# A change to a kernel

A Trainium2 kernel in raw Bass. Each change is traced through the code before it is run; then its result is given, and at the end why.

## The inputs

The reference program's inputs, by name, type and shape:

~~~text
x: float32 [6250, 96]
src: int32 [200000]
dst: int32 [200000]
edge_attr_17: float32 [200000, 17]
edge_attr_32: float32 [200000, 32]
L0_gnn_W: float32 [96, 96]
L0_gnn_b: float32 [96]
L1_gnn_mW1: float32 [128, 96]
L1_gnn_mb1: float32 [96]
L1_gnn_mW2: float32 [96, 96]
L1_gnn_mb2: float32 [96]
L1_gnn_gW1: float32 [128, 96]
L1_gnn_gb1: float32 [96]
L1_gnn_gW2: float32 [96, 1]
L1_gnn_gb2: float32 [1]
L1_gnn_uW1: float32 [192, 96]
L1_gnn_ub1: float32 [96]
L1_gnn_uW2: float32 [96, 96]
L1_gnn_ub2: float32 [96]
L1_gnn_ln_g: float32 [96]
L1_gnn_ln_b: float32 [96]
L2_gnn_W1: float32 [96, 17]
L2_gnn_b1: float32 [96]
L2_gnn_W2: float32 [96, 96]
L2_gnn_b2: float32 [96]
L2_gnn_Ws: float32 [96, 96]
L2_gnn_bs: float32 [96]
L2_gnn_Wn: float32 [96, 96]
L2_gnn_bn: float32 [96]
L3_gnn_W_in: float32 [96, 96]
L3_gnn_b_in: float32 [96]
L3_gnn_gcn_W: float32 [3, 96, 96]
L3_gnn_gcn_b: float32 [3, 96]
L3_gnn_W_out: float32 [96, 96]
L3_gnn_b_out: float32 [96]
~~~

## The kernel

This version passes the check below. Parts that the changes do not touch are left out, as marked.

~~~python
import numpy as np
import concourse.bass as bass
from concourse import mybir
from contextlib import ExitStack
F32 = mybir.dt.float32
I32 = mybir.dt.int32
BF16 = mybir.dt.bfloat16
F16 = mybir.dt.float16
ALU = mybir.AluOpType
ACT = mybir.ActivationFunctionType
AX = mybir.AxisListType
SP, PE, DVE, POOL, ACTE = (mybir.EngineType.SP, mybir.EngineType.PE, mybir.EngineType.DVE,
                           mybir.EngineType.Pool, mybir.EngineType.Activation)
P = 128
N, D, E = 6250, 96, 200000
EA, EB = 32, 17
NB = -(-N // P)
NP = NB * P
FULL = N // P
REST = N - FULL * P
SC = 16
COLS = -(-(-(-E // P)) // SC) * SC
# ... lines 23 to 26 left out
G = 4
GPI = 6
TILES = (E + NB * (P - 1)) // P
Q = -(-TILES // G)
T = Q * G
PIECES = 5
CP = 80
PIECE = E // PIECES
COPIES = 2 * PIECES + 2
assert E % PIECES == 0 and PIECE % CP == 0 and Q % GPI > 0
KB = EB + 1
assert EA * G == P
# ... lines 39 to 60 stand in the diff
TT = -(-(T2 + 64) // P) * P
KC = -(-T2 // (4 * P)) * 4
TP = KC * P
OCN = 8
OC = COLS // OCN
HEAVY = 1024
HV = SN // HEAVY
# ... lines 68 to 76 stand in the diff
EPS = 1e-5
class Signal:
    def __init__(self, ctx, nc, name):
        self.sem = ctx.enter_context(nc.semaphore(name))
# ... lines 81 to 85 left out
def turns(eng, stages, n=Q, unroll=GPI):
    def place(i, s, lag):
        q = i * unroll + (s - lag)
        if isinstance(i, int) and not 0 <= q < n:
            return None
        return q, i if s >= lag else i - 1, (s - lag) % unroll
    def turn(i):
        for s in range(unroll):
            for work, *lags in stages:
                places = [place(i, s, lag) for lag in lags]
                if len(places) > 1 and any(places):
                    work(*places)
                elif places[0]:
                    work(*places[0])
    turn(0)
    with eng.Fori(1, n // unroll) as i:
        turn(i)
    turn(n // unroll)
    turn(n // unroll + 1)
def wait_past(eng, sem, base, q):
    if isinstance(q, int) and q <= 0:
        return
    eng.wait_ge(sem, base + q)
def graph_kernel(nc, x_in, src_in, dst_in, e17, e32, w):
    out_h = w["out"]
    top = ExitStack()
    with top:
        def sem(name):
            return Signal(top, nc, name)
        def sbuf(name, shape, dt=F32, ctx=top):
            return ctx.enter_context(nc.sbuf_tensor(name, shape, dt))
# ... lines 117 to 120 left out
        tab2_h = nc.dram_tensor("node_rows_wide", (NP, 2 * D), F32, kind="Internal").ap()
        tab_v = tab_h.rearrange("(b p) d -> p b d", p=P)
        tab2_v = tab2_h.rearrange("(b p) d -> p b d", p=P)
# ... lines 124 to 130 stand in the diff
        disorder = sbuf("disorder", [1, 1], I32)
        rdeg = sbuf("rdeg", [P, NB])
        dinv = sbuf("dinv", [P, NB])
        iota = sbuf("iota", [P, P])
# ... lines 135 to 142 left out
        zeros = sbuf("zeros", [P, ZR * EA])
# ... lines 144 to 163 left out
        heavy_to = sbuf("heavy_to", [P, HV])
# ... lines 165 to 173 left out
        lane_all = sbuf("lane_all", [P, T], F32, mid)
        loaded = sem("loaded")
        made = sem("made")
# ... lines 177 to 181 left out
        tables_in = sem("tables_in")
# ... lines 183 to 246 left out
        ends_hot = sem("ends_hot")
        block_mm = sem("block_mm")
        sent = sem("sent")
        ends_out = sem("ends_out")
        ends_in = sem("ends_in")
        emptied = sem("emptied")
        nothing = sem("nothing")
        panel_kept = sem("panel_kept")
# ... lines 255 to 260 stand in the diff
        rows_split = sem("rows_split")
        pair_done = sem("pair_done")
        pair_kept = [sem(f"pair_kept{k}") for k in range(2)]
# ... lines 264 to 269 left out
        def dyn(start, n):
            return bass.ds(start, n)
        sort_ctx = ExitStack()
        with sort_ctx:
            def tmp(name, shape, dt=F32):
                return sbuf(name, shape, dt, sort_ctx)
# ... lines 276 to 288 left out
            count = tmp("count", [P, NB])
# ... lines 290 to 294 left out
            total = tmp("total", [P, NB])
            HC = SC // 2
# ... lines 297 to 304 left out
            with nc.Block("sort") as block:
                @block.sync
                def _(sp):
                    sp.wait_ge(vec.sem, 3)
                    for t, a in ((dst_i, dst_in), (src_i, src_in)):
                        lanes = a[0:(P - 1) * COLS].rearrange("(p j) -> p j", j=COLS)
# ... lines 311 to 357 left out
                def _(g):
                    g.iota(iota[:, :], [[1, P]], base=0, channel_multiplier=0,
                           allow_small_or_imprecise_dtypes=True).then_inc(made.sem, 1)
                    g.iota(pos[:, :], [[1, COLS]], base=1, channel_multiplier=COLS,
                           allow_small_or_imprecise_dtypes=True).then_inc(made.sem, 1)
# ... lines 363 to 366 left out
                    g.affine_select(out=ident[:, :], in_=ident[:, :], compare_op=ALU.not_equal, fill=1.0,
                                    base=0, pattern=[[-1, P]], channel_multiplier=1).then_inc(made.sem, 1)
                    g.affine_select(out=before[:, :], in_=before[:, :], compare_op=ALU.is_gt, fill=0.0,
                                    base=0, pattern=[[1, P]], channel_multiplier=-1).then_inc(made.sem, 1)
                MADE = 7
# ... lines 372 to 413 left out
            with nc.Block("arrange") as block:
# ... lines 415 to 455 left out
                def _(v):
                    with v.If(is_unsorted(DVE)):
# ... lines 458 to 489 left out
                        def body(i, k):
                            cols = dyn(i * SC + k * HC, HC)
# ... lines 492 to 524 left out
        ADJ_MADE = 10
        adj_ctx = ExitStack()
        with adj_ctx:
            def tmp(name, shape, dt=F32):
                return sbuf(name, shape, dt, adj_ctx)
            spare = h1[:, :, :].rearrange("p a b -> p (a b)")
# ... lines 531 to 563 stand in the diff
                part_tile = accT[32:33, 0:TP].bitcast(I32)
                part_at = stmp("part_at", [P, KC], I32)
                run_i = stmp("run_i", [P, 4, HV], I32)
# ... lines 567 to 574 left out
                row_no = stmp("row_no", [NB, 2])
                cnt = stmp("cnt", [NB, NW])
                til_i = stmp("til_i", [NB, NW], I32)
                til = stmp("til", [NB, NW])
# ... lines 579 to 592 stand in the diff
                ps_n = ctx.enter_context(nc.psum_tensor("ps_tiles", [P, 2, 512], F32))
                block = ctx.enter_context(nc.Block("keys"))
                m0, v0 = MADE, vec.n
# ... lines 596 to 602 stand in the diff
                    g.iota(row_no[:, 0:1], [[0, 1]], base=0, channel_multiplier=1,
                           allow_small_or_imprecise_dtypes=True).then_inc(made.sem, 1)
                    g.wait_ge(made.sem, m0 + 5)
                    g.affine_select(out=before2[:, :], in_=before2[:, :], compare_op=ALU.is_gt, fill=0.0,
                                    base=0, pattern=[[1, NB]], channel_multiplier=-1).then_inc(made.sem, 1)
                    g.iota(tile_no, [[1, T]], base=0, channel_multiplier=0,
                           allow_small_or_imprecise_dtypes=True).then_inc(made.sem, 1)
# ... lines 610 to 616 stand in the diff
                    for w_no in range(NW + 1):
                        g.indirect_dma_start(
                            out=starts_h, out_offset=bass.IndirectOffsetOnAxis(ap=put_at[:, w_no:w_no + 1], axis=0),
                            in_=info[:, w_no, :], in_offset=None).then_inc(starts_put.sem, 16)
# ... lines 621 to 627 left out
                def step(v, ins):
                    ins.then_inc(sorted_step.sem, 1)
                    sorted_step.n += 1
                def settle(v):
                    v.wait_ge(sorted_step.sem, sorted_step.n)
                def link(v, ins):
                    step(v, ins)
                    settle(v)
# ... lines 636 to 660 left out
                def count_chunk(v, c):
                    cols = slice(c * OC, (c + 1) * OC)
                    if c:
# ... lines 664 to 680 stand in the diff
                        v.tensor_copy(totals[:, k:k + 1], totals[:, k:k + 1]).then_inc(prefix_go.sem, 1)
                        v.wait_ge(prefixed.sem, k + 1)
                        link(v, v.tensor_copy(prefix[:, 2 * k:2 * k + 2], ps_p[0:NB, 2 * k:2 * k + 2]))
# ... lines 684 to 693 left out
                    link(v, v.tensor_scalar(first_i[:, :], first_i[:, :], LOG_P, None, ALU.logical_shift_right))
                    step(v, v.tensor_copy(til[:, :], til_i[:, :]))
                    link(v, v.tensor_copy(cnt[:, :], first_i[:, :]))
# ... lines 697 to 707 stand in the diff
                    step(v, v.tensor_tensor(til_place[:, 0:NW], til_end[:, :], til[:, :], ALU.subtract))
                    link(v, v.tensor_tensor(til_place[:, NW:NW + 1], prefix[:, 3:4], row_no[:, 0:1], ALU.add))
# ... lines 710 to 735 stand in the diff
                    link(v, v.tensor_copy(tiles_f, tiles_i))
                    for end, size, start in ((t_end, tiles_f, t_start), (e_end, total, e_start)):
                        link(v, v.tensor_tensor_scan(end, ones_b, size, 0.0, ALU.mult, ALU.add))
# ... lines 739 to 749 left out
                def take_nodes(v, half):
                    v.wait_ge(tables_in.sem, 2 + half)
# ... lines 752 to 758 left out
                def take_rows(v, half):
                    v.wait_ge(tables_in.sem, 4 + half)
# ... lines 761 to 790 left out
                def take_heavy(v, cur):
                    runs = keys[cur].rearrange("p (k e) -> p k e", k=HV)
                    first, last = runs[:, :, 0], runs[:, :, HEAVY - 1]
                    bits = keys_i[cur].rearrange("p (k e) -> p k e", k=HV)[:, :, 0]
                    real, same, other = (run_f[:, k, :] for k in range(3))
                    step(v, v.tensor_scalar(real, first, 1.0, None, ALU.is_lt))
# ... lines 797 to 803 stand in the diff
                    link(v, v.tensor_tensor(same, same, real, ALU.mult))
                    step(v, v.tensor_tensor(run_i[:, 0, :], run_i[:, 0, :], run_i[:, 1, :], ALU.bitwise_or))
                    step(v, v.tensor_tensor(run_i[:, 2, :], run_i[:, 2, :], run_i[:, 3, :], ALU.bitwise_or))
# ... lines 807 to 810 left out
                    for k in range(HV):
                        step(v, v.tensor_scalar(runs[:, k, :], runs[:, k, :], other[:, k:k + 1], same[:, k:k + 1],
                                                ALU.mult, ALU.add))
# ... lines 814 to 819 stand in the diff
                    v.wait_ge(made.sem, m0 + 1)
                    link(v, v.tensor_scalar(lane_gray[:, :], lane_no[:, :], 1, None, ALU.logical_shift_right))
# ... lines 822 to 827 left out
                    link(v, v.tensor_scalar(sign[:, :], sign_i[:, :], -2.0, 1.0, ALU.mult, ALU.add))
                    step(v, v.memset(keys[0][:, COLS:SN], 1.0))
                    key, piece = keys_i[0][:, 0:COLS], keys_i[1][:, 0:COLS]
# ... lines 831 to 844 stand in the diff
                    count_chunk(v, 0)
                    cur = 0
# ... lines 847 to 865 left out
                        if k == LOG_SN + 1:
                            describe_tiles(v)
# ... lines 868 to 882 stand in the diff
                                 zeros[:, 0:TT * 3 // P]).then_inc(starts_zero.sem, 16)
                    sp.wait_ge(ends_out.sem, 1)
                    sp.dma_start(ends_h, end_i[:, :]).then_inc(ends_in.sem, 16)
                    sp.wait_ge(ends_in.sem, 16)
                    sp.dma_start(panel_end, ends_h.rearrange("(o b) k -> o (b k)", o=1)).then_inc(ends_in.sem, 16)
                    sp.wait_ge(starts_put.sem, 16 * (NW + 1))
                    sp.dma_start(table.rearrange("p t c -> p (t c)"),
                                 starts_h[0:T2, :].rearrange("(o t) c -> o (t c)", o=1)
                                 .to_broadcast([P, 3 * T2])).then_inc(starts_in.sem, 16)
                    with sp.If(is_unsorted(SP)):
                        sp.sem_inc(copied.sem, 16 * COPIES)
                    with sp.Else():
                        for to, of, c in ((attr_a_h, e32, EA), (attr_b_h, e17, EB)):
                            for k in range(PIECES):
                                piece = slice(k * PIECE, (k + 1) * PIECE)
# ... lines 898 to 900 left out
                            sp.dma_start(to[E:PADDED, :].rearrange("(p j) c -> p (j c)", j=ZR),
                                         zeros[0:(PADDED - E) // ZR, 0:ZR * c]).then_inc(copied.sem, 16)
# ... lines 903 to 905 left out
                    at, cur = sorted_in[0]
                    sp.wait_ge(sorted_step.sem, at)
                    sp.dma_start(keys_h.rearrange("(p j) c -> p (j c)", p=P), keys[cur]).then_inc(keys_out.sem, 16)
                    sp.wait_ge(ends_in.sem, 32)
                @block.tensor
                def _(pe):
# ... lines 912 to 927 stand in the diff
                        pe.matmul(ps_p[0:NB, 2 * k + 1:2 * k + 2], ones2[:, :], totals[:, k:k + 1], start=True,
                                  stop=True).then_inc(prefixed.sem, 1)
                    for n in range(4):
# ... lines 931 to 935 left out
                        last.then_inc(tables_in.sem, 1)
                    for n, (at, cur) in enumerate(turns_at):
                        pe.wait_ge(sorted_step.sem, at)
# ... lines 939 to 952 left out
                def _(a):
                    for n, (at, cur) in enumerate(turns_at):
                        for b in range(4):
                            a.wait_ge(sort_turned.sem, 4 * n + b + 1)
                            a.activation(keys[1 - cur][:, b * 512:(b + 1) * 512], ps_t[:, b, :],
                                         ACT.Copy).then_inc(sort_kept.sem, 1)
                    by_k = part_keys.bitcast(F32).rearrange("p (t n) -> p n t", n=KC)
                    for n in range(0, KC, 4):
                        a.wait_ge(part_turned.sem, n // 4 + 1)
                        a.activation(by_k[:, n:n + 4, :], ps_t[:, n // 4 % 4, :].rearrange("p (k t) -> p k t", t=P),
                                     ACT.Copy).then_inc(part_kept.sem, 1)
# ... lines 964 to 1016 stand in the diff
                            if k in PANEL_GROUPS:
# ... lines 1018 to 1025 stand in the diff
                            a.wait_ge(block_mm.sem, ends[k])
                            a.activation(panels[:, k, 0:PANEL_COLS[k]], ps_b[:, bank:bank + PANEL_COLS[k]],
# ... lines 1028 to 1051 stand in the diff
                @block.sync
                def _(sp):
                    def send(i):
                        for k in range(NK):
                            sp.wait_ge(panel_kept.sem, i * NK + k + 1)
                            sp.sem_inc(sent.sem, 1)
                            sp.dma_start(adj_h[k * P:(k + 1) * P, dyn(i * PANEL_COLS[k], PANEL_COLS[k])],
                                         panels[:, k, 0:PANEL_COLS[k]]).then_inc(panel_out[k].sem, 16)
# ... lines 1060 to 1068 left out
        def centre_step(v, src, dst, s):
# ... lines 1070 to 1072 left out
            v.tensor_tensor(dst[:, b, :], src[:, b, :], spread(s_sum, s), ALU.subtract).then_inc(centred.sem, 1)
# ... lines 1074 to 1120 left out
        def norm_relu(table, turned_to=None, ones=(), clear=True, squares=None, centred_already=False):
            with ExitStack() as ctx:
                ps = ctx.enter_context(nc.psum_tensor(nc_name("psT"), [P, 2, 2, 4, P], F32))
# ... lines 1124 to 1183 left out
        def load_adjacency(sp, ring, used, panels=range(NK)):
# ... lines 1185 to 1191 left out
        def multiply_panels(pe, ring, nodes, width, ps, turn, need, after):
            def panel(k, blocks):
                cols = blocks * P
# ... lines 1195 to 1229 left out
        def mean_layer():
            with ExitStack() as ctx:
                nodes = ctx.enter_context(nc.sbuf_tensor("mean_rows", [P, SB, 3 * D + 1], BF16))
                heavy_rows = ctx.enter_context(nc.sbuf_tensor("mean_heavy", [P, HV, D], F32))
                ring = ctx.enter_context(nc.sbuf_tensor("adj_ring", [P, NC, CB * 4 * P], F16))
# ... lines 1235 to 1237 left out
                with nc.sbuf_tensor("mean_rest", [P, 2, GB, D], F32) as rest:
# ... lines 1239 to 1288 left out
                ps = ctx.enter_context(nc.psum_tensor("ps_mean", [P, 4, 512], F32))
# ... lines 1290 to 1321 left out
        def graph_layers():
            cur = h
            with ExitStack() as ctx:
# ... lines 1325 to 1329 left out
                ring = ctx.enter_context(nc.sbuf_tensor("adj_ring2", [P, NC, CB * 4 * P], F16))
# ... lines 1331 to 1526 left out
        def node_product(terms, width, reader):
            pitch = 256 if width > P else P
            banks = -(-GB * pitch // 512)
            with ExitStack() as ctx:
                ps = ctx.enter_context(nc.psum_tensor(nc_name("psN"), [P, 2, banks * 512 // pitch, pitch], F32))
# ... lines 1532 to 1547 left out
        def edge_pass(kind, table, width):
            first = kind == "gated"
            ctx = ExitStack()
            with ctx:
                def tmp(name, shape, dt=F32):
                    return sbuf(nc_name(name), shape, dt, ctx)
                def psum(name, shape):
                    return ctx.enter_context(nc.psum_tensor(nc_name(name), shape, F32))
# ... lines 1556 to 1595 left out
                def past(eng, sig, q):
                    wait_past(eng, sig.sem, base[sig], q)
# ... lines 1598 to 1634 left out
                def hots_and_adds(v, with_hots, with_adds):
# ... lines 1636 to 1652 left out
                    for j in range(G):
                        if with_hots:
                            lane = lane_all[:, dyn(q * G + j, 1)]
# ... lines 1656 to 1748 left out
                if kind == "filter":
# ... lines 1750 to 1774 left out
                    def _(v):
                        def times(q, turn, r):
# ... lines 1777 to 1779 left out
                            v.tensor_tensor(msg[:, r % 3, :, :], ps_w[:, r % 2, :, 0:D], rows[:, r, :, :],
                                            ALU.mult).then_inc(edge_used.sem, 1)
# ... lines 1782 to 1796 left out
                    attrT.n += Q
                    edge_mm2.n += Q
                if kind == "gated":
                    for s in (logits, gate_ready, gate1):
                        s.n += Q
        made.n = MADE + ADJ_MADE + 1
        def vector_reader(steps):
            def reader(block, ps, p0):
                @block.vector
                def _(v):
                    for s in range(GS):
# ... lines 1808 to 1829 left out
        def keep_wide(block, ps, p0):
            s0, k0 = stored.n, product_kept.n
            @block.scalar
            def _(a):
                for s in range(GS):
# ... lines 1835 to 1837 left out
                    a.activation(wide[:, s % 2, :, :], ps[:, s % 2, 0:GB, 0:2 * D],
                                 ACT.Copy).then_inc(product_kept.sem, 1)
# ... lines 1840 to 1850 left out
        with nc.psum_tensor("ps_agg", [P, 2, 512], F32) as ps_a, nc.psum_tensor("ps_hid", [P, 2, 512], F32) as ps_b, \
                nc.psum_tensor("ps_upd", [P, 2, 8, P], F32) as ps_c, \
                nc.sbuf_tensor("sq_upd", [P, NB, D], F32) as sq, nc.Block() as block:
# ... lines 1854 to 1939 left out
        with nc.sbuf_tensor("sq_l2", [P, NB, D], F32) as sq:
# ... lines 1941 to 1993 left out
~~~

## The check

Each version is built for the chip and then run in the instruction-level simulator with its race detector on. The run must end, and the outputs must be finite and agree with the reference within bounds. A version can fail by a data race, a semaphore race, a deadlock, NaN or inf, wrong values, a read of memory that it has not written, or a refusal by the build. The simulator fills memory that was never written with NaN and refuses most reads of bytes that still belong to an earlier tile.

## Change 1, to the kernel above

~~~diff
--- before.py
+++ after.py
@@ -39,22 +39,27 @@
 SN = 2048
 LOG_SN = 11
 KEYS = P * SN
-WD = 256
-ENDS = 1 + WD // P
+QW = 4
+WD = QW * P
 NW = -(-NP // WD)
-WB = 5
+WB = 4
+LOG_WD = 9
 BUCKETS = NB * NW
+LB = NB + QW - 1
 NB_BITS = 64
 BASE = 0x20000000
 GK = 16
 HALF = GK // 2
+LR = 8
+LH = LR // 2
 LOG_P = 7
 PARTS = E // P + BUCKETS
 Q2 = -(-PARTS // GK)
 T2 = Q2 * GK
 HB = 2
 HK = 4
-NK = -(-NW // 2)
+HOT = P + WD
+NK = NW
 PANELS = NB * NK
 PANEL_GROUPS = {0: 4, 4: 4, 8: NK - 8}
 BANKS = 8
@@ -68,9 +73,9 @@
 SB = NB + HV
 NC = 3
 CB = SB // NC
-PANEL_COLS = tuple(min(2 * WD, NP - 2 * k * WD) for k in range(NK))
+PANEL_COLS = tuple(min(WD, NP - k * WD) for k in range(NK))
 assert CB * NC == SB and PANEL_COLS[NK - 1] == P
-assert (NB - 1) % BANKS == 0 and TP <= 2 * SN and NK <= 13 and KEYS > E + P and NW <= 1 << WB and COLS % OCN == 0
+assert (Q2 - 1) // LH * LH * GK + LH * GK <= TP and (NB - 1) % BANKS == 0 and TP <= 2 * SN and NK <= 13 and KEYS > E + P and NW <= 1 << WB and COLS % OCN == 0
 ZR = 8
 GB = 7
 GS = NB // GB
@@ -124,7 +129,7 @@
         keys_h = nc.dram_tensor("sorted_keys", (KEYS // P, P), F32, kind="Internal").ap()
         starts_h = nc.dram_tensor("bucket_starts", (TT, 3), F32, kind="Internal").ap()
         ends_h = nc.dram_tensor("panel_ends", (NB, NK), I32, kind="Internal").ap()
-        adj_h = nc.dram_tensor("adjacency", (NK * P, SB * 2 * WD), F16, kind="Internal").ap()
+        adj_h = nc.dram_tensor("adjacency", (NK * P, SB * WD), F16, kind="Internal").ap()
         x = sbuf("x", [P, NB, D])
         h1 = sbuf("h", [P, NB, D + 1])
         h = h1[:, :, 0:D]
@@ -255,6 +260,7 @@
         panel_out = [sem(f"panel_out{k}") for k in range(NK)]
         heavy_out = sem("heavy_out")
         heavy_cells = sem("heavy_cells")
+        lanes_in = sem("lanes_in")
         heavy_in = sem("heavy_in")
         adj_in = [sem(f"adj_in{k}") for k in range(NC)]
         adj_used = sem("adj_used")
@@ -531,33 +537,35 @@
             part_bucket = tmp("part_bucket", [P, TP])
             part_col, part_panel = (lower[k:k + 1, 0:T2].bitcast(I32) for k in (0, 96))
             panel_end = accT[64:65, 0:PANELS].bitcast(I32)
-            lanes = tmp("lanes", [P, ENDS, TP], BF16)
-            iota_h = tmp("iota_h", [P, P, HK], BF16)
+            lanes = tmp("lanes", [P, 2, TP])
+            iota_h = tmp("iota_h", [P, WD], F16)
+            heavy_cell = tmp("heavy_cell", [P, NK, HV, WD], F16)
             with ExitStack() as ctx:
                 def stmp(name, shape, dt=F32):
                     return sbuf(name, shape, dt, ctx)
                 src_k, dst_k = ends_k[:, 0, :], ends_k[:, 1, :]
                 work = ends_k[:, :, :].rearrange("p a b -> p (a b)").bitcast(F32)
-                lane_space = lanes[:, :, :].rearrange("p c t -> p (c t)")
-                src_b, dst_w, dst_half = (lane_space[:, k * COLS:(k + 1) * COLS] for k in range(3))
-                numbers = lane_space[:, 3 * COLS:3 * TP].bitcast(F32)
+                lane_space = lanes[:, :, :].rearrange("p c t -> p (c t)").bitcast(BF16)
+                src_b, dst_w, dst_quarter = (lane_space[:, k * COLS:(k + 1) * COLS] for k in range(3))
+                numbers = lane_space[:, 3 * COLS:4 * TP].bitcast(F32)
                 tile_no = numbers[0:NB, 0:T]
-                block_w, of_window, of_upper, of_lower = (numbers[:, T + k * P:T + (k + 1) * P] for k in range(4))
-                assert T + 4 * P <= 3 * (TP - COLS) // 2
+                block_w, of_window, *of_quarter = (numbers[:, T + k * P:T + (k + 1) * P] for k in range(2 + QW))
+                assert T + (2 + QW) * P <= (4 * TP - 3 * COLS) // 2 and COLS % 2 == 0
                 row_f = tile_row[:, :].bitcast(F32)
                 PC = T // 4
+                QB = NW * QW
                 assert T % 4 == 0 and PC <= 512
-                by_block = [spare[:, k * (NB + 1):(k + 1) * (NB + 1)] for k in range(10)]
+                by_block = [spare[:, k * QB:(k + 1) * QB] for k in range(10)]
                 total, tiles_f, tiles, t_end, t_start, e_end, e_start, ones_b, counts, stairs = by_block
                 tiles_i = tiles.bitcast(I32)
-                squares = [spare[0:NB, (10 + k) * (NB + 1):(10 + k) * (NB + 1) + NB] for k in range(4)]
+                squares = [spare[0:NB, (10 + k) * QB:(10 + k) * QB + NB] for k in range(4)]
                 gap, gap_step, diag, diag2 = squares
                 start_col, gap_col = stairs[0:NB, 0:1], stairs[0:NB, 1:2]
                 both_keys = stmp("keys", [P, 2 * SN])
                 keys = [both_keys[:, k * SN:(k + 1) * SN] for k in range(2)]
                 keys_i = [t.bitcast(I32) for t in keys]
-                shared = stmp("shared", [P, max(3 * T2, (NB + 1 + NW) * OC // 2)])
-                onehots = shared[:, 0:(NB + 1 + NW) * OC // 2].bitcast(BF16).rearrange("p (a b) -> p a b", b=OC)
+                shared = stmp("shared", [P, max(3 * T2, (LB + NW) * OC // 2)])
+                onehots = shared[:, 0:(LB + NW) * OC // 2].bitcast(BF16).rearrange("p (a b) -> p a b", b=OC)
                 table = shared[:, 0:3 * T2].rearrange("p (t c) -> p t c", c=3)
                 part_rows = shared[:, 0:TP].rearrange("p (k e) -> p k e", e=P)
                 part_keys = both_keys[:, 0:TP].bitcast(I32)
@@ -579,14 +587,11 @@
                 first_i = stmp("first_i", [NB, NW], I32)
                 totals = stmp("totals", [NB, 2])
                 prefix = stmp("prefix", [NB, 4])
-                cnt_end = stmp("cnt_end", [NB, NW])
-                til_end = stmp("til_end", [NB, NW])
-                til_place = stmp("til_place", [NB, NW + 1])
+                cnt_end, til_end, panel_f, til_place, info = (lane_all[0:NB, k * 16:k * 16 + n]
+                                                              for k, n in enumerate((NW, NW, NW, NW + 1, 3 * NW + 3)))
+                info = info.rearrange("p (w c) -> p w c", c=3)
                 put_at = stmp("put_at", [NB, NW + 1], I32)
-                info = stmp("info", [NB, NW + 1, 3])
-                panel_i = stmp("panel_i", [NB, 2, NW], I32)
-                panel_f = stmp("panel_f", [NB, 1, NW])
-                end_i = stmp("end_i", [NB, NK], I32)
+                panel_i, end_i = (lane_all[0:NB, 112 + k * 16:112 + k * 16 + NW].bitcast(I32) for k in range(2))
                 ps_t = ctx.enter_context(nc.psum_tensor("ps_keys", [P, 4, 512], F32))
                 ps_c = ctx.enter_context(nc.psum_tensor("ps_counts", [P, 512], F32))
                 ps_p = ctx.enter_context(nc.psum_tensor("ps_prefix", [P, 512], F32))
@@ -596,7 +601,7 @@
                 @block.gpsimd
                 def _(g):
                     g.iota(lane_no[:, :], [[0, 1]], base=0, channel_multiplier=1).then_inc(made.sem, 1)
-                    g.iota(iota_h[:, :, :], [[1, P], [0, HK]], base=0, channel_multiplier=0,
+                    g.iota(iota_h[:, :], [[1, WD]], base=0, channel_multiplier=0,
                            allow_small_or_imprecise_dtypes=True).then_inc(made.sem, 1)
                     g.memset(ones2[:, :], 1.0).then_inc(made.sem, 1)
                     g.memset(before2[:, :], 1.0).then_inc(made.sem, 1)
@@ -610,7 +615,7 @@
                     g.iota(row_f, [[P, T]], base=0, channel_multiplier=0,
                            allow_small_or_imprecise_dtypes=True).then_inc(made.sem, 1)
                     g.memset(block_w[0:NB, :], float(P)).then_inc(made.sem, 1)
-                    g.iota(of_window[0:NB + 1, :], [[0, P]], base=0, channel_multiplier=1,
+                    g.iota(of_window[0:LB, :], [[0, P]], base=0, channel_multiplier=1,
                            allow_small_or_imprecise_dtypes=True).then_inc(made.sem, 1)
                     g.wait_ge(starts_zero.sem, 16)
                     g.wait_ge(starts_go.sem, 1)
@@ -664,17 +669,22 @@
                         v.wait_ge(onehot_used.sem, c)
                     for k in range(NB):
                         v.tensor_scalar(onehots[:, k, :], src_b[:, cols], float(k), None, ALU.is_equal)
-                    v.tensor_copy(onehots[:, NB, :], dst_half[:, cols])
+                    for k in range(1, QW):
+                        v.tensor_scalar(onehots[:, NB + k - 1, :], dst_quarter[:, cols], float(k), None, ALU.is_equal)
                     for k in range(NW):
-                        last = v.tensor_scalar(onehots[:, NB + 1 + k, :], dst_w[:, cols], float(k), None, ALU.is_equal)
+                        last = v.tensor_scalar(onehots[:, LB + k, :], dst_w[:, cols], float(k), None, ALU.is_equal)
                     last.then_inc(onehot_ready.sem, 1)
                 def place_buckets(v):
                     v.wait_ge(made.sem, m0 + ADJ_MADE)
                     v.sem_inc(passed_v.sem, 1)
                     v.wait_ge(onehot_used.sem, OCN)
-                    step(v, v.tensor_scalar(of_upper[0:NB + 1, :], of_window[0:NB + 1, :], float(NB), None, ALU.is_equal))
-                    link(v, v.tensor_copy(counts[0:NB + 1, 0:NW], ps_c[0:NB + 1, 0:NW]))
-                    link(v, v.tensor_scalar(of_lower[0:NB + 1, :], of_upper[0:NB + 1, :], -2.0, 1.0, ALU.mult, ALU.add))
+                    for k in range(1, QW):
+                        step(v, v.tensor_scalar(of_quarter[k][0:LB, :], of_window[0:LB, :], float(NB + k - 1), None,
+                                                ALU.is_equal))
+                    step(v, v.tensor_scalar(of_quarter[0][0:LB, :], of_window[0:LB, :], float(NB), -2.0, ALU.is_ge,
+                                            ALU.mult))
+                    link(v, v.tensor_copy(counts[0:LB, 0:NW], ps_c[0:LB, 0:NW]))
+                    link(v, v.tensor_scalar(of_quarter[0][0:LB, :], of_quarter[0][0:LB, :], 1.0, None, ALU.add))
                     v.sem_inc(tables_go.sem, 1)
                     def rank_by_block(size, end, k):
                         link(v, v.reduce_sum(totals[:, k:k + 1], size[:, :], AX.X))
@@ -697,11 +707,10 @@
                     link(v, v.tensor_tensor(til[:, :], til[:, :], cnt[:, :], ALU.subtract))
                     link(v, v.tensor_scalar(til[:, :], til[:, :], 1.0, 1.0, ALU.add, ALU.max))
                     rank_by_block(til, til_end, 1)
-                    step(v, v.tensor_copy(end_i[:, 0:NW // 2], til_end[:, 1:NW:2]))
-                    v.tensor_copy(end_i[:, NW // 2:NK], til_end[:, NW - 1:NW]).then_inc(ends_out.sem, 1)
+                    v.tensor_copy(end_i[:, :], til_end[:, :]).then_inc(ends_out.sem, 1)
                     step(v, v.memset(info[:, NW, 0:1], 1.0))
                     step(v, v.memset(info[:, NW, 1:2], float(NB << WB)))
-                    step(v, v.memset(info[:, NW, 2:3], float((PANELS + 1 << 12) + PANELS % BANKS * 2 * WD)))
+                    step(v, v.memset(info[:, NW, 2:3], float((PANELS + 1 << 12) + PANELS % BANKS * WD)))
                     link(v, v.tensor_scalar(row_no[:, 1:2], row_no[:, 0:1], float(1 << WB), None, ALU.mult))
                     step(v, v.tensor_scalar(info[:, 0:NW, 0], cnt[:, :], 1.0, None, ALU.add))
                     step(v, v.tensor_scalar(info[:, 0:NW, 1], iota[0:NB, 0:NW], row_no[:, 1:2], None, ALU.add))
@@ -710,26 +719,19 @@
                     place_panels(v)
                     v.tensor_copy(put_at[:, :], til_place[:, :]).then_inc(starts_go.sem, 1)
                 def place_panels(v):
-                    of_window, panel = panel_i[:, 0, :], panel_i[:, 1, :]
-                    link(v, v.tensor_copy(of_window, iota[0:NB, 0:NW]))
-                    link(v, v.tensor_scalar(panel, of_window, 1, None, ALU.logical_shift_right))
-                    step(v, v.tensor_scalar(of_window, of_window, 1, LOG_P + 1, ALU.bitwise_and, ALU.logical_shift_left))
-                    link(v, v.tensor_copy(til[:, :], panel))
+                    panel = panel_i[:, :]
                     link(v, v.tensor_scalar(row_no[:, 1:2], row_no[:, 0:1], float(NK), None, ALU.mult))
-                    link(v, v.tensor_scalar(til[:, :], til[:, :], row_no[:, 1:2], None, ALU.add))
+                    link(v, v.tensor_scalar(til[:, :], iota[0:NB, 0:NW], row_no[:, 1:2], None, ALU.add))
                     link(v, v.tensor_copy(panel, til[:, :]))
-                    link(v, v.tensor_scalar(panel, panel, BANKS - 1, LOG_P + 2, ALU.bitwise_and, ALU.logical_shift_left))
-                    link(v, v.tensor_tensor(panel, panel, of_window, ALU.bitwise_or))
-                    link(v, v.tensor_copy(panel_f[:, 0, :], panel))
+                    link(v, v.tensor_scalar(panel, panel, BANKS - 1, LOG_WD, ALU.bitwise_and, ALU.logical_shift_left))
+                    step(v, v.tensor_copy(panel_f[:, :], panel))
                     link(v, v.tensor_scalar(til[:, :], til[:, :], 1.0, 4096.0, ALU.add, ALU.mult))
-                    link(v, v.tensor_tensor(info[:, 0:NW, 2], til[:, :], panel_f[:, 0, :], ALU.add))
+                    link(v, v.tensor_tensor(info[:, 0:NW, 2], til[:, :], panel_f[:, :], ALU.add))
                 def list_tiles(v):
                     v.wait_ge(tables_in.sem, 1)
-                    upper, lower_half = ps_p[:, 2 * P:2 * P + NW], ps_p[:, P:P + NW]
-                    halves = total.rearrange("p (w h) -> p w h", h=2)
-                    link(v, v.memset(ones_b, 1.0))
-                    step(v, v.tensor_copy(halves[:, :, 0], lower_half))
-                    link(v, v.tensor_copy(halves[:, :, 1], upper))
+                    step(v, v.memset(ones_b, 1.0))
+                    link(v, v.tensor_copy(total.rearrange("p (w h) -> p h w", h=QW),
+                                          ps_p[:, P:P + QB].rearrange("p (h w) -> p h w", h=QW)))
                     link(v, v.tensor_scalar(tiles_f, total, float(P - 1), None, ALU.add))
                     link(v, v.tensor_copy(tiles_i, tiles_f))
                     link(v, v.tensor_scalar(tiles_i, tiles_i, LOG_P, None, ALU.logical_shift_right))
@@ -797,7 +799,7 @@
                     link(v, v.tensor_tensor(same, first, last, ALU.is_equal))
                     step(v, v.tensor_scalar(run_i[:, 0, :], bits, 13, (NB_BITS - 1) * P, ALU.logical_shift_right,
                                             ALU.bitwise_and))
-                    step(v, v.tensor_scalar(run_i[:, 1, :], bits, 8, P - 1, ALU.logical_shift_right, ALU.bitwise_and))
+                    step(v, v.tensor_scalar(run_i[:, 1, :], bits, LOG_WD, P - 1, ALU.logical_shift_right, ALU.bitwise_and))
                     step(v, v.tensor_scalar(run_i[:, 2, :], bits, 7, ((1 << WB) - 1) * WD, ALU.logical_shift_right,
                                             ALU.bitwise_and))
                     step(v, v.tensor_scalar(run_i[:, 3, :], bits, WD - 1, None, ALU.bitwise_and))
@@ -814,6 +816,13 @@
                     settle(v)
                     link(v, v.tensor_tensor(real, real, same, ALU.mult))
                     link(v, v.tensor_copy(heavy_at[:, :], real))
+                def mark_heavy(v):
+                    for k in range(NK):
+                        cols = PANEL_COLS[k]
+                        for n in range(HV):
+                            last = v.tensor_scalar(heavy_cell[:, k, n, 0:cols], iota_h[:, 0:cols], float(WD * k),
+                                                   heavy_to[:, n:n + 1], ALU.add, ALU.is_equal)
+                    last.then_inc(heavy_cells.sem, 1)
                 turns_at, sorted_in = [], []
                 @block.vector
                 def _(v):
@@ -831,14 +840,14 @@
                     link(v, v.tensor_scalar(piece, src_k, 7, None, ALU.logical_shift_right))
                     step(v, v.tensor_copy(src_b, piece))
                     link(v, v.tensor_scalar(key, piece, 20, None, ALU.logical_shift_left))
-                    link(v, v.tensor_scalar(piece, src_k, P - 1, 8, ALU.bitwise_and, ALU.logical_shift_left))
+                    link(v, v.tensor_scalar(piece, src_k, P - 1, LOG_WD, ALU.bitwise_and, ALU.logical_shift_left))
                     link(v, v.tensor_tensor(key, key, piece, ALU.bitwise_or))
-                    link(v, v.tensor_scalar(piece, dst_k, 8, None, ALU.logical_shift_right))
+                    link(v, v.tensor_scalar(piece, dst_k, LOG_WD, None, ALU.logical_shift_right))
                     step(v, v.tensor_copy(dst_w, piece))
-                    link(v, v.tensor_scalar(src_k, piece, 15, None, ALU.logical_shift_left))
+                    link(v, v.tensor_scalar(src_k, piece, LOG_P + LOG_WD, None, ALU.logical_shift_left))
                     link(v, v.tensor_tensor(key, key, src_k, ALU.bitwise_or))
-                    link(v, v.tensor_scalar(piece, dst_k, LOG_P, 1, ALU.logical_shift_right, ALU.bitwise_and))
-                    step(v, v.tensor_copy(dst_half, piece))
+                    link(v, v.tensor_scalar(piece, dst_k, LOG_P, QW - 1, ALU.logical_shift_right, ALU.bitwise_and))
+                    step(v, v.tensor_copy(dst_quarter, piece))
                     settle(v)
                     link(v, v.tensor_scalar(piece, dst_k, WD - 1, BASE, ALU.bitwise_and, ALU.bitwise_or))
                     link(v, v.tensor_tensor(key, key, piece, ALU.bitwise_or))
@@ -868,15 +877,16 @@
                     settle(v)
                     take_heavy(v, cur)
                     sorted_in.append((sorted_step.n, cur))
+                    mark_heavy(v)
                     v.wait_ge(part_kept.sem, KC // 4)
                     piece = part_rows.rearrange("p k e -> p (k e)")
                     piece_i = piece.bitcast(I32)
-                    link(v, v.tensor_scalar(piece_i, part_keys, 8, 0xFFFFF, ALU.logical_shift_right, ALU.bitwise_and))
+                    link(v, v.tensor_scalar(piece_i, part_keys, LOG_WD, (NB_BITS << WB + LOG_P) - 1, ALU.logical_shift_right,
+                                            ALU.bitwise_and))
                     step(v, v.tensor_scalar(part_keys, part_keys, WD - 1, None, ALU.bitwise_and))
                     link(v, v.tensor_copy(piece, piece_i))
                     step(v, v.tensor_tensor(lanes[:, 0, :], piece, part_bucket[:, :], ALU.add))
-                    step(v, v.tensor_copy(lanes[:, 1, :], part_keys))
-                    link(v, v.tensor_scalar(lanes[:, 2, :], part_keys, float(P), None, ALU.subtract))
+                    link(v, v.tensor_copy(lanes[:, 1, :], part_keys))
                 @block.sync
                 def _(sp):
                     sp.dma_start(starts_h.rearrange("(p j) c -> p (j c)", p=P),
@@ -912,16 +922,17 @@
                     def count(c):
                         pe.wait_ge(onehot_ready.sem, c + 1)
                         for k in range(OC):
-                            last = pe.matmul(ps_c[0:NB + 1, 0:NW], onehots[:, 0:NB + 1, k],
-                                             onehots[:, NB + 1:NB + 1 + NW, k],
+                            last = pe.matmul(ps_c[0:LB, 0:NW], onehots[:, 0:LB, k],
+                                             onehots[:, LB:LB + NW, k],
                                              start=(c == 0 and k == 0), stop=(c == OCN - 1 and k == OC - 1))
                         last.then_inc(onehot_used.sem, 1)
                     for c in range(OCN):
                         count(c)
                     pe.wait_ge(tables_go.sem, 1)
-                    pe.matmul(ps_p[:, P:P + NW], of_lower[0:NB + 1, :], counts[0:NB + 1, 0:NW], start=True, stop=True)
-                    pe.matmul(ps_p[:, 2 * P:2 * P + NW], of_upper[0:NB + 1, :], counts[0:NB + 1, 0:NW], start=True,
-                              stop=True).then_inc(tables_in.sem, 1)
+                    for k in range(QW):
+                        last = pe.matmul(ps_p[:, P + k * NW:P + (k + 1) * NW], of_quarter[k][0:LB, :],
+                                         counts[0:LB, 0:NW], start=True, stop=True)
+                    last.then_inc(tables_in.sem, 1)
                     for k in range(2):
                         pe.wait_ge(prefix_go.sem, k + 1)
                         pe.matmul(ps_p[0:NB, 2 * k:2 * k + 1], before2[:, :], totals[:, k:k + 1], start=True, stop=True)
@@ -964,53 +975,54 @@
             with ExitStack() as ctx:
                 def btmp(name, shape, dt=F32):
                     return sbuf(name, shape, dt, ctx)
-                end_hot = btmp("end_hot", [P, HB, GK // HK, ENDS, P, HK], BF16)
-                flat_hot = end_hot[:, :, :, :, :, :].rearrange("p r n c l k -> p r n (c l) k")
-                src_hot, dst_hot = flat_hot[:, :, :, 0:P, :], flat_hot[:, :, :, P:P + WD, :]
-                panels = btmp("panels", [P, NK, 2 * WD], F16)
-                target = btmp("target", [P, 2 * WD])
-                heavy_cell = btmp("heavy_cell", [P, NK, HV, 2 * WD], F16)
-                ps_b = ctx.enter_context(nc.psum_tensor("ps_blocks", [P, BANKS * 2 * WD], F32))
+                end_hot = btmp("end_hot", [P, HB, GK, HOT], F16)
+                lane_ring = btmp("lane_ring", [P, 2, LR * GK])
+                panels = spare[:, 0:NK * WD // 2].bitcast(F16).rearrange("p (k c) -> p k c", c=WD)
+                ps_b = ctx.enter_context(nc.psum_tensor("ps_blocks", [P, BANKS * WD], F32))
                 block = ctx.enter_context(nc.Block("adjacency"))
-                no_lanes = btmp("no_lanes", [P, 2 * WD], BF16)
+                no_lanes = btmp("no_lanes", [P, WD], BF16)
                 def past(eng, sig, q):
                     wait_past(eng, sig.sem, 0, q)
                 @block.vector
                 def _(v):
                     v.memset(no_lanes[:, :], 0.0).then_inc(nothing.sem, 1)
                     def hots(q, turn, r):
-                        for n in range(GK // HK):
-                            if n * HK % HALF == 0:
-                                empty = v.value_load(part_panel[:, dyn(q * GK + n * HK + HALF - 1, 1)], min_val=1,
+                        if r % LH == 0:
+                            v.wait_ge(lanes_in.sem, turn * (LR // LH) + r // LH + 1)
+                        for j in range(GK):
+                            if j % HALF == 0:
+                                empty = v.value_load(part_panel[:, dyn(q * GK + j + HALF - 1, 1)], min_val=1,
                                                      max_val=PANELS + 1)
-                                past(v, block_mm, (q - HB) * GK + n * HK + HALF)
+                                past(v, block_mm, (q - HB) * GK + j + HALF)
                                 v.sem_inc(passed_v.sem, 1)
                                 v.wait_ge(emptied.sem, empty)
-                            lane = lanes[:, :, dyn(q * GK + n * HK, HK)].unsqueeze(2)
-                            v.tensor_tensor(end_hot[:, r, n, :, :, :],
-                                            iota_h[:, :, :].unsqueeze(1).to_broadcast([P, ENDS, P, HK]),
-                                            lane.to_broadcast([P, ENDS, P, HK]), ALU.is_equal).then_inc(ends_hot.sem, 1)
-                    turns(v, [(hots, 0)], Q2, HB)
+                            at = r * GK + j
+                            v.tensor_scalar(end_hot[:, r % HB, j, 0:P], iota_h[:, 0:P], lane_ring[:, 0, at:at + 1],
+                                            None, ALU.is_equal)
+                            last = v.tensor_scalar(end_hot[:, r % HB, j, P:HOT], iota_h[:, :],
+                                                   lane_ring[:, 1, at:at + 1], None, ALU.is_equal)
+                            if j % HK == HK - 1:
+                                last.then_inc(ends_hot.sem, 1)
+                    turns(v, [(hots, 0)], Q2, LR)
                 @block.tensor
                 def _(pe):
                     pe.wait_ge(nothing.sem, 1)
                     for b in range(BANKS):
-                        pe.matmul(ps_b[:, b * 2 * WD:(b + 1) * 2 * WD], no_lanes[:, 0:P], no_lanes[:, :],
+                        pe.matmul(ps_b[:, b * WD:(b + 1) * WD], no_lanes[:, 0:P], no_lanes[:, :],
                                   start=True, stop=True).then_inc(emptied.sem, 1)
                     def count(q, turn, r):
                         at = nc.values_load_multi_w_load_instructions(
-                            part_col[:, dyn(q * GK, GK)], [PE], min_val=0, max_val=BANKS * 2 * WD - WD,
+                            part_col[:, dyn(q * GK, GK)], [PE], min_val=0, max_val=(BANKS - 1) * WD,
                             skip_runtime_bounds_check_because="a window's columns in one of the banks")[1]
                         for j in range(GK):
                             if j % HK == 0:
                                 past(pe, ends_hot, q * (GK // HK) + j // HK + 1)
-                            pe.matmul(ps_b[:, dyn(at[j], WD)], src_hot[:, r, j // HK, :, j % HK],
-                                      dst_hot[:, r, j // HK, :, j % HK],
+                            pe.matmul(ps_b[:, dyn(at[j], WD)], end_hot[:, r % HB, j, 0:P], end_hot[:, r % HB, j, P:HOT],
                                       start=False, stop=True, skip_group_check=True).then_inc(block_mm.sem, 1)
-                    turns(pe, [(count, 0)], Q2, HB)
+                    turns(pe, [(count, 0)], Q2, LR)
                 @block.scalar
                 def _(a):
-                    none = zeros[:, 0:1].to_broadcast([P, 2 * WD])
+                    none = zeros[:, 0:1].to_broadcast([P, WD])
                     def take(i, place):
                         later = place > 0 or not isinstance(i, int)
                         for k in range(NK):
@@ -1018,8 +1030,8 @@
                                 ends = nc.values_load_multi_w_load_instructions(
                                     panel_end[0:1, dyn(i * NK + k, PANEL_GROUPS[k])], [ACTE], min_val=1, max_val=T2)[1]
                                 ends = dict(zip(range(k, NK), ends))
-                            bank = (place * NK + k) % BANKS * 2 * WD
-                            old = (place * NK + k - 1) % BANKS * 2 * WD
+                            bank = (place * NK + k) % BANKS * WD
+                            old = (place * NK + k - 1) % BANKS * WD
                             if not isinstance(i, int):
                                 a.wait_ge(panel_out[k].sem, i * 16)
                                 a.sem_inc(passed_a.sem, 1)
@@ -1028,24 +1040,22 @@
                                          ACT.Copy).then_inc(panel_kept.sem, 1)
                             if k > 0 or later:
                                 a.wait_ge(panel_kept.sem, i * NK + k)
-                                a.activation(ps_b[:, old:old + 2 * WD], none, ACT.Copy).then_inc(emptied.sem, 1)
+                                a.activation(ps_b[:, old:old + WD], none, ACT.Copy).then_inc(emptied.sem, 1)
                     take(0, 0)
                     with a.Fori(0, (NB - 1) // BANKS) as n:
                         for place in range(1, BANKS + 1):
                             take(n * BANKS + place, place)
                 @block.gpsimd
                 def _(g):
-                    g.iota(target[:, :], [[1, 2 * WD]], base=0, channel_multiplier=0,
-                           allow_small_or_imprecise_dtypes=True).then_inc(made.sem, 1)
-                    g.wait_ge(made.sem, MADE + ADJ_MADE + 1)
-                    for k in range(NK):
-                        for n in range(HV):
-                            last = g.tensor_scalar(heavy_cell[:, k, n, 0:PANEL_COLS[k]], target[:, 0:PANEL_COLS[k]],
-                                                   heavy_to[:, n:n + 1], float(-2 * WD * k), ALU.subtract, ALU.is_equal)
-                        last.then_inc(heavy_cells.sem, 1)
+                    def lane_turns(q, turn, r):
+                        if r % LH == 0:
+                            past(g, ends_hot, (q - LH) * (GK // HK))
+                            g.tensor_copy(lane_ring[:, :, r * GK:(r + LH) * GK],
+                                          lanes[:, :, dyn(q * GK, LH * GK)]).then_inc(lanes_in.sem, 1)
+                    turns(g, [(lane_turns, 0)], Q2, LR)
+                    g.wait_ge(heavy_cells.sem, 1)
                     for k in range(NK):
                         cols = PANEL_COLS[k]
-                        g.wait_ge(heavy_cells.sem, k + 1)
                         g.dma_start(adj_h[k * P:(k + 1) * P, NB * cols:SB * cols].rearrange("p (n c) -> p n c", n=HV),
                                     heavy_cell[:, k, :, 0:cols]).then_inc(heavy_out.sem, 16)
                     g.wait_ge(heavy_out.sem, 16 * NK)
~~~

### Trace

1. Hunks in order.
- Constants: WD 256→512, WB 5→4, LOG_WD=9, LB, LR/LH; NW, T2, TP, NK follow. PANEL_COLS is recast and an assert added.
- adj_h columns are renamed; a semaphore `lanes_in` is added.
- `lanes` becomes fp32 [P,2,TP]; `iota_h` becomes F16 [P,WD]; `heavy_cell` moves up to the outer context; the aliases in `lane_space`, `spare` and `shared` are resized.
- Small tables (`cnt_end`, `info`, `end_i` and others) move into `lane_all`.
- Pool iotas in "keys" change shape.
- count_chunk, place_buckets, place_panels and list_tiles go from halves to quarters.
- Key shifts change 8→9; `mark_heavy` is added on DVE.
- PE counts and table matmuls change.
- Adjacency block: `end_hot`, `lane_ring`, `panels` in `spare`; DVE hots, PE, ACT and Pool rewritten. Pool's `target` iota and its `made` increment are removed.

2. Constants. NB=49, NP=6272, NW=ceil(6272/512)=13, BUCKETS=637, PARTS=1562+637=2199, Q2=138, T2=2208, KC=20, TP=2560. NK=13, PANELS=637. PANEL_COLS[12]=6272−6144=128=P. The new assert gives 137//4·64+64=2240≤2560, (49−1)%8=0, 13≤16. All hold.

3. Aliases. `lane_space` has 4·2560=10240 bf16 elements; three COLS=1568 arrays take 4704, leaving 2768 fp32. T+6·128=1612+768=2380 fits. `by_block` takes 520 and the squares end at 13·52+49=725, inside spare's 49·97=4753. `panels` needs 13·256=3328 words of spare. In `lane_all` the pieces start at 0, 16, 32, 48, 64 (42 wide), 112 and 128, with no overlap. Whether a left-out line writes `lane_all` while the DMAs still read `info` cannot be seen.

4. Space. Adjacency residents: lanes 20480, part_bucket 10240, iota_h 1024, heavy_cell 26624, end_hot 2·16·640·2=40960, lane_ring 1024, no_lanes 1024: 101376 bytes. The old set was 18432+12288+1024+24576+13312+2048+26624+1024=99328. Growth there is 2 KiB. In "keys", heavy_cell adds 26624 while shared falls from 33600 to 26496. The full total cannot be formed because other tensors are left out.

5. Key fields. Does a field collide? Block sits at bits 20–25, window at 16–19 (`LOG_P + LOG_WD`), source lane at 9–15, target at 0–8. take_heavy: `bits >> 13` masked with 63·128 gives block·128; `>> 9` gives the lane; `>> 7` masked with 15·512 gives window·512. The part mask `(64 << 11) - 1` keeps 17 bits, which is exact in fp32. The fields agree.

6. Counts. For a row below NB, of_quarter[0] is 0·(−2)+1=1; for rows 49..51 it is −1. So quarter 0 is the sum over blocks minus quarters 1 to 3. PE writes columns 128..179 of ps_p with separate closed groups; `start` clears bits, not data, as the Trainium skill's PSUM page says. `total.rearrange("p (w h) -> p h w")` orders blocks as 4w+h. Correct, provided the left-out padding stays outside windows 0..12.

7. place_panels. Could `row_no[:, 1:2]` or `til` be overwritten too early? `link(... til_place[:, NW:NW + 1] ...)` settles all steps first. Bank column = (panel & 7)·512, at most 3584 = `(BANKS - 1) * WD`; panel+1 sits at bit 12. The step on `panel_f` is settled by the following link before the add reads it. Closed.

8. mark_heavy. `iota_h + 512k == heavy_to`: iota reaches 511, exact in F16; the sum is fp32. take_heavy ends in links, and `iota_h` was awaited through `m0 + ADJ_MADE`. Pool's `g.wait_ge(heavy_cells.sem, 1)` is met by the last tensor_scalar. Closed.

9. Lane ring. Pool copies at q=0,4,...,136, making 35 increments. DVE waits for `turn * 2 + r // 4 + 1`: q=0 →1, q=4 →2, q=8 (turn 1) →3, q=136 (turn 17, r=0) →35. Pool's refill at q=8 waits for ends_hot ≥16, four turns of four, so q=0..3 are consumed. At q=4 the count is 0 and skipped, rightly, as half 1 is fresh. The slice at q=136 ends at 2240, in bounds. Pool and DVE form no cycle: the first fill of half 0 depends on nothing, and each refill waits only for DVE's earlier turns.

10. end_hot. Slot r%2 with LR=8 even keeps parity. DVE at q, j=0 waits block_mm ≥(q−2)·16+8, covering j=0..7; at j=8, (q−2)·16+16. PE waits ends_hot q·4+j//4+1, and DVE increments at j%4==3. F16 on both operands. The pointer scalar is fp32. Sound.

11. ACT. Banks (place·13+k)%8·512 are one bank each; after eight blocks 104%8=0, so the loop repeats its bank numbering. Emptied starts at 8 from PE. Values match `info`'s column.

12. The `made` semaphore. Which increments remain? "keys" Pool: lane_no, iota_h, ones2, before2, row_no (5, matching `g.wait_ge(made.sem, m0 + 5)`), the affine_select, tile_no, row_f, block_w, of_window: 10, equal to `ADJ_MADE = 10`. The eleventh was
`g.iota(target[:, :], [[1, 2 * WD]] ...).then_inc(made.sem, 1)`,
awaited by `g.wait_ge(made.sem, MADE + ADJ_MADE + 1)`. Both are removed, and the new Pool block increments only `lanes_in` and `heavy_out`. So the semaphore stands at 7+10=17 after the adjacency.

13. Is anything still built on 18? Past the edge-pass definition the untouched line reads
`made.n = MADE + ADJ_MADE + 1`.
It sets the software count to 18, one more than the hardware can hold. A later Pool instruction that increments `made.sem`, with a wait for `made.n` plus one, would wait for 19 with 18 delivered. Nothing printed lowers the count or adds the missing increment. The consumers are in left-out lines, but that assignment has a purpose only as a base for later waits. A wait at the bare `made.n` would also fail, at 17 against 18.

14. Could the extra increment come from elsewhere? No added line increments `made.sem`; the ten of step 12 exhaust ADJ_MADE, and the place_buckets wait for `m0 + ADJ_MADE` was already exact. MADE=7 belongs to the "sort" block, untouched. So the gap stands.

15. Weighing. The keys, counts, rings and banks trace clean. Space in "keys" and the unseen writers of `lane_all` remain minor uncertainties. The one printed disagreement is the lost `made` increment against the kept base of 18. If a later block waits on that base, the wait is short by one on every schedule, and its engine stops for ever. Forecast: a deadlock after the adjacency is built.

Verdict before the run: it deadlocks (chance of passing: 24 in 100).

### Result

The version deadlocked.

~~~text
DeadlockException: Deadlock detected!
simulate(): machine quiescent with 6 timeline(s) still parked — deadlock:
  Core 0: PL waits for an instruction of its own.
  The program has branches, so an instruction said to be still to come may never run.
  Core 0: PL is stuck at I-10439 (Memset, kernel.py:1152): made (Sem101) is 18 and must be >= 19. PL I-10439 (Memset, kernel.py:1152) would add 1, but PL is stuck at it; 9 more instructions would add to it.
  Core 0: SP is stuck at I-10530 (EventSemaphore, just before kernel.py:1199): barrier_Pool_Activation_PE_DVE_SP_release (Sem97) is 0 and must be >= 1. PL I-10533 (EventSemaphore) would add 4, but comes 4 instructions after I-10439, where PL is stuck; 16 more instructions would add to it.
  Core 0: ACT is stuck at I-10524 (EventSemaphore, just before kernel.py:1278): barrier_Pool_Activation_PE_DVE_SP_release (Sem97) is 0 and must be >= 1. PL I-10533 (EventSemaphore) would add 4, but comes 4 instructions after I-10439, where PL is stuck; 16 more instructions would add to it.
  Core 0: DVE is stuck at I-10528 (EventSemaphore, just before kernel.py:1259): barrier_Pool_Activation_PE_DVE_SP_release (Sem97) is 0 and must be >= 1. PL I-10533 (EventSemaphore) would add 4, but comes 4 instructions after I-10439, where PL is stuck; 16 more instructions would add to it.
  ... the rest is left out
~~~

## Trying a fix

Steps 12 and 13 found it. The Pool `Memset` needs `made` at 19 and sees 18: likely 17 real increments plus one later, against `made.n = MADE + ADJ_MADE + 1`. The base must become 17; restoring an idle increment would only feed a stale count.

~~~diff
--- before.py
+++ after.py
@@ -1810,5 +1810,5 @@
                     for s in (logits, gate_ready, gate1):
                         s.n += Q
-        made.n = MADE + ADJ_MADE + 1
+        made.n = MADE + ADJ_MADE
         def vector_reader(steps):
             def reader(block, ps, p0):
~~~

With the base at 17, the `Memset` likely waits for 18, which the message shows delivered, and the barrier waits of the other engines follow it. No instruction or byte is added. The remaining risk is a fault in later layers that the deadlock hid: `panels` now lies in `spare`, a view of `h1`, and wrong adjacency values would show only at the outputs. The traced counts and fields agree, so a pass is likely. Chance of passing: 84 in 100.

The patched version passed the check.

The pass shows that the kept base was the only fault this check finds: with 17 the later waits are met and the outputs agree with the reference. The patch cures the fault and gives up no overlap and no part of the change; the patched version was not run on a chip. That the `Memset` builds its wait from `made.n`, and that one later increment raised the count to 18, was a guess at left-out lines, marked as likely; the pass bears it out.

## Why change 1 failed

A wait for at least a count is met only if the increments delivered can reach it, so a base set by hand above the increments made before it can leave later waits short for ever. One set below them can let later waits pass early. The rule is arithmetic in the code. Before the change the `target` iota supplied the increment that the `+ 1` in `made.n = MADE + ADJ_MADE + 1` counted. A chip would hang too: the Trainium skill's page on debugging hangs lists unsatisfiable semaphore waits as a cause. Not run there.

The trace in hindsight. The forecast was right, and by the real cause. Steps 12 and 13 decided it, with the count of 17 against a kept base of 18 and the wait "for 19 with 18 delivered". Step 13 rested on left-out consumers of `made.n`; the message supplies one, the Memset I-10439. The pass of the patched version, which differs from the failing one only in that line, settles the doubts of step 4 about space and of step 3 about `lane_all`, as far as this check goes, and the proviso in step 6 about padding.

To carry over. When a change adds or deletes an instruction that increments a counting semaphore, recount the increments and compare them with every hand-set software base for that semaphore, including assignments far from the edited block.
